# A change to a kernel

A Trainium2 kernel in Tile for eight cores. Each change is traced through the code before it is run; then its result is given, and at the end why.

## The inputs

From the reference program:

~~~python
kernel_name = 'mk_hybrid_d1_jaxref_r8_004daf'
~~~

The reference program's inputs, by name, type and shape, before any split over the cores:

~~~text
L0_attn_a_x: bfloat16 [4, 1024, 256]
L0_attn_a_w_qkv: bfloat16 [256, 768]
L0_attn_a_w_out: bfloat16 [256, 256]
L0_attn_a_ln_scale: bfloat16 [16]
L0_attn_a_ln_bias: bfloat16 [16]
L0_attn_b_delta: bfloat16 [256, 16, 1]
L0_attn_b_alpha: bfloat16 [256, 16, 1]
L0_attn_b_beta: bfloat16 [256, 16, 1]
L0_attn_b_gamma: bfloat16 [256, 16]
L0_ffn_gate_w: bfloat16 [16, 256]
L0_ffn_w1: bfloat16 [16, 352, 256]
L0_ffn_w2: bfloat16 [16, 256, 176]
L0_ffn_shared_w1: bfloat16 [704, 256]
L0_ffn_shared_w2: bfloat16 [256, 352]
~~~

## The kernel

This version passes the check below.

~~~python
import ml_dtypes
import numpy as np
import concourse.bass as bass
import concourse.tile as tile
from concourse import mybir
F32 = mybir.dt.float32
BF16 = mybir.dt.bfloat16
ACT = mybir.ActivationFunctionType
ALU = mybir.AluOpType
AX = mybir.AxisListType
GROUPS = [list(range(8))]
EPS = 1e-5
def input_shard_spec():
    return {}
def _tables():
    i = np.arange(128)
    ident = np.eye(128)
    same = (i[:, None] // 16) == (i[None, :] // 16)
    cen = ident - same / 16.0
    blk = same / 16.0
    hsel = ((i[:, None] // 16) == np.arange(8)[None, :]) / 16.0
    rep = (i[:, None] == (i[None, :] % 16)).astype(np.float64)
    even = ((i // 16) % 2 == 0).astype(np.float64)[:, None]
    tri = (i[None, :] >= i[:, None]).astype(np.float64)
    small = np.concatenate([ident, cen, blk, rep, even, 1 - even, hsel, tri], axis=1)
    inv = 1.0 / 10000.0 ** (np.arange(0, 16, 2, dtype=np.float32) / np.float32(16))
    ang = np.arange(1024, dtype=np.float32)[None, :] * inv[i % 8][:, None].astype(np.float32)
    sign = np.where((i % 16) < 8, -1.0, 1.0)[:, None]
    rope = np.concatenate([np.cos(ang), np.sin(ang) * sign], axis=1)
    return small.astype(ml_dtypes.bfloat16), rope.astype(ml_dtypes.bfloat16)
def kernel(tc: tile.TileContext, ins: dict, outs: list) -> None:
    nc = tc.nc
    x_in = ins["L0_attn_a_x"]
    wqkv = ins["L0_attn_a_w_qkv"]
    wout_in = ins["L0_attn_a_w_out"]
    out = outs[0]
    small_np, rope_np = _tables()
    small_d = nc.inline_tensor(small_np, name="tbl_small")
    rope_d = nc.inline_tensor(rope_np, name="tbl_rope")
    pid = nc.sync.partition_id()
    bat = pid % 4
    hf = pid // 4
    from contextlib import ExitStack
    with ExitStack() as st:
        cst = st.enter_context(tc.tile_pool(name="cst", bufs=1))
        wk = st.enter_context(tc.tile_pool(name="wk", bufs=2))
        pl = st.enter_context(tc.tile_pool(name="pl", bufs=4))
        ps = st.enter_context(tc.tile_pool(name="ps", bufs=1, space=bass.MemoryType.PSUM))
        dr = st.enter_context(tc.tile_pool(name="dr", bufs=1, space=bass.MemoryType.DRAM))
        def psum(tag, shape, dt=F32):
            return ps.tile(shape, dt, tag=tag, bufs={"s": 2, "f": 1, "o": 2}[tag], name="ps_" + tag)
        NOSYNC = mybir.DependencyInfo(mybir.DependencyClass.NoSync, mybir.DependencyReason.DATA)
        def behind(inst, earlier):
            tc.add_manual_dep(inst.ins, earlier.ins.name, NOSYNC, reason="issue order")
            return inst
        last = {}
        xb = cst.tile([128, 8, 256], BF16, name="xb")
        xv = x_in.rearrange("b (t p) d -> b p t d", p=128)
        for h in range(2):
            nc.sync.dma_start(
                out=xb[:, 4 * h : 4 * h + 4, :],
                in_=xv[bass.ds(bat, 1), :, 4 * h : 4 * h + 4, :].rearrange("o p t d -> (o p) t d"),
            )
            if h == 0:
                wsl = cst.tile([128, 2, 3, 128], BF16, name="wsl")
                wv = wqkv.rearrange("(k p) (s f c) -> f k p s c", p=128, s=3, f=2)
                for k in range(2):
                    nc.sync.dma_start(
                        out=wsl[:, k, :, :],
                        in_=wv[bass.ds(hf, 1), k, :, :, :].rearrange("o p s c -> (o p) s c"),
                    )
        small = cst.tile([128, 650], BF16, name="small")
        nc.scalar.dma_start(out=small[:], in_=small_d[:, :])
        rope = cst.tile([128, 2, 1024], BF16, name="rope")
        rv_ = rope_d[:, :].rearrange("p (s n) -> p s n", s=2)
        for c in range(2):
            nc.scalar.dma_start(out=rope[:, :, 512 * c : 512 * c + 512], in_=rv_[:, :, 512 * c : 512 * c + 512])
        ident, cen, blk, rep = (small[:, 128 * j : 128 * j + 128] for j in range(4))
        hsel = small[:, 514:522]
        tri = small[:, 522:650]
        lnp = cst.tile([128, 2], BF16, name="lnp")
        nc.vector.memset(lnp[:], 0.0)
        nc.gpsimd.dma_start(out=lnp[0:16, 0:1], in_=ins["L0_attn_a_ln_scale"][:].unsqueeze(1))
        nc.gpsimd.dma_start(out=lnp[0:16, 1:2], in_=ins["L0_attn_a_ln_bias"][:].unsqueeze(1))
        epst = cst.tile([128, 1], F32, name="epst")
        nc.vector.memset(epst[:], EPS)
        mhalf = cst.tile([128, 2], F32, name="mhalf")
        nc.vector.memset(mhalf[:], -0.5)
        nc.scalar.preload_act_table(ACT.Sqrt)
        w1 = ins["L0_ffn_w1"].rearrange("e o h -> (e o) h")
        w1T = cst.tile([128, 2, 5632], BF16, name="w1T")
        sw1T = cst.tile([128, 2, 704], BF16, name="sw1T")
        gwT = cst.tile([128, 2, 16], BF16, name="gwT")
        w2f = wk.tile([128, 16, 2, 176], BF16, name="w2f", tag="wide", bufs=2)
        w2n = wk.tile([128, 2, 22, 128], BF16, name="w2n", tag="wide", bufs=2)
        w2T = cst.tile([128, 22, 256], BF16, name="w2T")
        sw2f = cst.tile([128, 2, 384], BF16, name="sw2f")
        sw2T = cst.tile([128, 3, 256], BF16, name="sw2T")
        w1R = cst.tile([128, 2, 2, 6, 128], BF16, name="w1R")
        wout = cst.tile([128, 2, 256], BF16, name="wout")
        xres = cst.tile([128, 2, 2, 256], BF16, name="xres")
        dab = cst.tile([128, 2, 4, 16], BF16, name="dab")
        def load_weights():
            nc.gpsimd.memset(sw2f[:, :, 352:384], 0.0)
            nc.sync.dma_start_transpose(out=gwT[:], in_=ins["L0_ffn_gate_w"][:, :])
            nc.sync.dma_start_transpose(out=sw1T[:], in_=ins["L0_ffn_shared_w1"][:, :])
            nc.sync.dma_start(out=w2f[:], in_=ins["L0_ffn_w2"].rearrange("e (p k) i -> p e k i", k=2))
            nc.sync.dma_start(
                out=sw2f[:, :, 0:352], in_=ins["L0_ffn_shared_w2"].rearrange("(p k) i -> p k i", k=2)
            )
            for q in range(4):
                nc.sync.dma_start_transpose(
                    out=w1T[:, :, 1408 * q : 1408 * q + 1408], in_=w1[1408 * q : 1408 * q + 1408, :]
                )
            for k in range(2):
                nc.gpsimd.tensor_copy(out=w2n[:, k, 0:16, :], in_=w2f[:, :, k, 0:128])
                for kk in range(2):
                    nc.gpsimd.tensor_copy(
                        out=w2n[:, k, 16 + 3 * kk : 19 + 3 * kk, :].rearrange("p s (e j) -> p s e j", e=8),
                        in_=w2f[:, 8 * kk : 8 * kk + 8, k, 128:176].rearrange("p e (s j) -> p s e j", s=3),
                    )
            for k in range(2):
                nc.sync.dma_start_transpose(
                    out=sw2T[:, :, 128 * k : 128 * k + 128], in_=sw2f[:, k, :]
                )
                nc.sync.dma_start_transpose(
                    out=w2T[:, :, 128 * k : 128 * k + 128],
                    in_=w2n[:, k, :, :].rearrange("p t c -> p (t c)"),
                )
            for a in range(2):
                for tt in range(2):
                    for bb in range(2):
                        nc.sync.dma_start(
                            out=xres[64 * bb : 64 * bb + 64, a, tt, :],
                            in_=x_in[2 * tt + bb, bass.ds(pid * 64 + 512 * a, 64), :],
                        )
            nc.sync.dma_start(out=wout[:], in_=wout_in.rearrange("(k p) e -> p k e", p=128))
            for j, nm in enumerate(("delta", "alpha", "beta")):
                nc.sync.dma_start(
                    out=dab[:, :, j, :], in_=ins["L0_attn_b_" + nm].rearrange("(k p) n o -> p k (n o)", p=128)
                )
            nc.sync.dma_start(
                out=dab[:, :, 3, :], in_=ins["L0_attn_b_gamma"].rearrange("(k p) n -> p k n", p=128)
            )
        def load_weights2():
            w1Tv = w1T[:].rearrange("p k (e o) -> p k e o", e=16)
            for k in range(2):
                for g in range(2):
                    for kk in range(2):
                        o = 176 * g + 128
                        behind(nc.gpsimd.tensor_copy(
                            out=w1R[:, k, g, 3 * kk : 3 * kk + 3, :].rearrange("p s (e j) -> p s e j", e=8),
                            in_=w1Tv[:, k, 8 * kk : 8 * kk + 8, o : o + 48].rearrange("p e (s j) -> p s e j", s=3),
                        ), last["sq1"])
        def transposes_done():
            for d, src in (
                (0, w1T[:, 0, 0:5632:1408]), (4, w2T[:, 21, 0:256:128]), (6, sw2T[:, 2, 0:256:128]),
                (8, sw1T[:, 0, 0:1]), (9, gwT[:, 0, 0:1]),
            ):
                n = src.shape[1]
                behind(nc.gpsimd.tensor_copy(out=recv[0][:, 0, d : d + n], in_=src), last["sq0"])
        dg = cst.tile([128, 4, 2, 128], BF16, name="dg")
        def conv_kernel():
            sg2 = cst.tile([128, 2, 2, 16], F32, name="sg2")
            behind(nc.scalar.activation(out=sg2[:], in_=dab[:, :, 0:2, :], func=ACT.Tanh, scale=0.5), last["sil"])
            nc.gpsimd.tensor_scalar(out=sg2[:], in0=sg2[:], scalar1=0.5, scalar2=0.5, op0=ALU.mult, op1=ALU.add)
            pp = cst.tile([128, 2, 16], F32, name="pp")
            qq = cst.tile([128, 2, 16], F32, name="qq")
            ww = cst.tile([128, 4, 2, 16], F32, name="ww")
            nc.gpsimd.tensor_mul(out=pp[:], in0=sg2[:, :, 0, :], in1=sg2[:, :, 1, :])
            nc.gpsimd.tensor_scalar(out=qq[:], in0=pp[:], scalar1=-1.0, scalar2=1.0, op0=ALU.mult, op1=ALU.add)
            nc.gpsimd.tensor_mul(out=pp[:], in0=pp[:], in1=dab[:, :, 2, :])
            nc.gpsimd.tensor_mul(out=pp[:], in0=pp[:], in1=dab[:, :, 3, :])
            nc.gpsimd.tensor_scalar(out=ww[:, 0], in0=pp[:], scalar1=0.25, scalar2=None, op0=ALU.mult)
            for s in range(1, 4):
                nc.gpsimd.tensor_mul(out=ww[:, s], in0=ww[:, s - 1], in1=qq[:])
            kc = cst.tile([128, 4, 2], F32, name="kc")
            nc.vector.reduce_sum(out=kc[:], in_=ww[:], axis=AX.X)
            for s in range(4):
                for k in range(2):
                    nc.vector.tensor_scalar(
                        out=dg[:, s, k, :], in0=ident, scalar1=kc[:, s, k : k + 1], scalar2=None, op0=ALU.mult
                    )
        wsw = cst.tile([128, 2, 2, 128], BF16, name="wsw")
        gb = cst.tile([128, 2], F32, name="gb")
        ceng = cst.tile([128, 128], BF16, name="ceng")
        xn = xb
        evod = cst.tile([128, 2], F32, name="evod")
        nc.vector.tensor_copy(out=evod[:], in_=small[:, 512:514])
        xnT = cst.tile([128, 2, 1024], BF16, name="xnT")
        kT = cst.tile([128, 1024], BF16, name="kT")
        qT = cst.tile([128, 2, 1024], BF16, name="qT")
        vv = cst.tile([128, 8, 8, 17], BF16, name="vv")
        def prep_small():
            for k in range(2):
                sv = wsl[:, k, 0:2, :].rearrange("p s (h t j) -> p (s h) t j", t=2, j=8)
                dv = wsw[:, k, :, :].rearrange("p s (h t j) -> p (s h) t j", t=2, j=8)
                for t in range(2):
                    nc.gpsimd.tensor_copy(out=dv[:, :, t, :], in_=sv[:, :, 1 - t, :])
            warm = cst.tile([128, 512], BF16, name="warm")
            nc.vector.memset(warm[:], 0.0)
            wp = psum("f", [128, 512])
            for _ in range(18):
                nc.tensor.matmul(wp[:], lhsT=warm[:, 0:128], rhs=warm[:], start=True, stop=True)
            lnb = cst.tile([128, 128], BF16, name="lnb")
            nc.gpsimd.tensor_copy(out=lnb[:], in_=lnp[:, 0:1].to_broadcast([128, 128]))
            gbp = psum("o", [128, 130])
            nc.tensor.matmul(gbp[:, 0:128], lhsT=lnb[:], rhs=rep, start=True, stop=True)
            nc.tensor.matmul(gbp[:, 128:130], lhsT=rep, rhs=lnp[:], start=True, stop=True)
            nc.scalar.copy(out=gb[:], in_=gbp[:, 128:130])
            nc.vector.tensor_mul(out=ceng[:], in0=gbp[:, 0:128], in1=cen)
        wrk = [cst.tile([128, 4, 8], F32, name=f"wrk{c}") for c in range(2)]
        qf, sq, pcs, pgs, t12s = {}, {}, {}, {}, {}
        def ln_in(c):
            mv = cst.tile([128, 4, 2], F32, name=f"mvA{c}")
            sd = cst.tile([128, 4], F32, name=f"sdA{c}")
            for t in range(4):
                bs = pl.tile([128, 6], F32, name="bs")
                st_ = nc.vector.bn_stats(out=bs[:], in_=xb[:, 4 * c + t, :])
                if c == 1:
                    behind(st_, last["xnT0"])
                nc.vector.bn_aggr(out=mv[:, t, :], in_=bs[:])
            nc.scalar.activation(out=sd[:], in_=mv[:, :, 1], func=ACT.Sqrt, bias=epst[:])
            nc.vector.reciprocal(out=sd[:], in_=sd[:])
            if c == 1:
                nm = cst.tile([128, 4], F32, name="nmA")
                nc.vector.scalar_tensor_tensor(
                    out=nm[:], in0=mv[:, :, 0], scalar=-1.0, in1=sd[:], op0=ALU.mult, op1=ALU.mult
                )
            for t in range(4):
                xt_ = xb[:, 4 * c + t, :]
                if c == 0:
                    nc.vector.tensor_scalar(
                        out=xt_, in0=xt_, scalar1=mv[:, t, 0:1], scalar2=sd[:, t : t + 1],
                        op0=ALU.subtract, op1=ALU.mult,
                    )
                else:
                    nc.scalar.activation(
                        out=xt_, in_=xt_, func=ACT.Identity, scale=sd[:, t : t + 1], bias=nm[:, t : t + 1]
                    )
        def tr_in(c):
            pt = psum("o", [128, 2, 512], BF16)
            for k in range(2):
                for t in range(4):
                    nc.tensor.transpose(
                        pt[:, k, 128 * t : 128 * t + 128], xn[:, 4 * c + t, 128 * k : 128 * k + 128], ident
                    )
            nc.scalar.copy(out=xnT[:, 0, 512 * c : 512 * c + 512], in_=pt[:, 0])
            last[f"xnT{c}"] = nc.vector.tensor_copy(out=xnT[:, 1, 512 * c : 512 * c + 512], in_=pt[:, 1])
        def proj(c, s):
            cs = slice(512 * c, 512 * c + 512)
            pab = psum("s", [128, 2, 512])
            for w, W in enumerate((wsl, wsw)):
                for k in range(2):
                    nc.tensor.matmul(pab[:, w, :], lhsT=W[:, k, s, :], rhs=xnT[:, k, cs], start=k == 0, stop=k == 1)
            t12 = wk.tile([128, 2, 512], BF16, name="t12")
            nc.vector.tensor_mul(out=t12[:], in0=pab[:], in1=rope[:, :, cs])
            t12s[c, s] = t12
        def center(c, s, part):
            t12 = t12s[c, s]
            if part == 0:
                if s == 1:
                    pcg = psum("f", [128, 2, 512])
                    pcs[c, s], pgs[c, s] = pcg[:, 0, :], pcg[:, 1, :]
                else:
                    pcs[c, s], pgs[c, s] = psum("o", [128, 512])[:], psum("o", [128, 512])[:]
            o_, m_ = (pcs[c, s], cen) if part == 0 else (pgs[c, s], ceng[:])
            nc.tensor.matmul(o_, lhsT=m_, rhs=t12[:, 0], start=True, stop=False)
            nc.tensor.matmul(o_, lhsT=m_, rhs=t12[:, 1], start=False, stop=True)
            if part == 0:
                sq[c, s] = wk.tile([128, 512], BF16, name="sq")
                nc.scalar.activation(out=sq[c, s][:], in_=o_, func=ACT.Square)
        def scale_qk(c, s):
            cs = slice(512 * c, 512 * c + 512)
            pc, q_ = pcs[c, s], sq[c, s]
            nc.tensor.matmul(pc, lhsT=blk, rhs=q_[:], start=True, stop=True)
            if s == 1:
                hs = psum("s", [128, 32])
                for t in range(4):
                    nc.tensor.matmul(
                        hs[:, 8 * t : 8 * t + 8], lhsT=q_[:, 128 * t : 128 * t + 128], rhs=hsel, start=True, stop=True
                    )
            sig = wk.tile([128, 512], F32, name="sig")
            last[f"sqrt{c}"] = nc.scalar.activation(out=sig[:], in_=pc, func=ACT.Sqrt, bias=epst[:])
            if s == 1:
                dst = kT[:, cs]
            else:
                qfull = wk.tile([128, 512], BF16, name="qf")
                dst = qfull[:]
            nc.vector.scalar_tensor_tensor(
                out=dst, in0=sig[:], scalar=gb[:, 1:2], in1=pgs[c, s], op0=ALU.mult, op1=ALU.add
            )
            if s == 1:
                wf = wrk[c][:].rearrange("p t h -> p (t h)")
                nc.vector.tensor_scalar(out=wf, in0=hs[:], scalar1=EPS, scalar2=None, op0=ALU.add)
                nc.vector.tensor_mul(out=wf, in0=wf, in1=wf)
                nc.vector.reciprocal(out=wf, in_=wf)
            if s == 0:
                for g in range(2):
                    nc.vector.tensor_scalar(
                        out=qT[:, g, cs], in0=dst, scalar1=evod[:, g : g + 1], scalar2=None, op0=ALU.mult
                    )
        def values(c):
            pv = psum("f", [128, 4, 8, 16])
            for t in range(4):
                for k in range(2):
                    nc.tensor.matmul(
                        pv[:, t].rearrange("p h d -> p (h d)"),
                        lhsT=xnT[:, k, 512 * c + 128 * t : 512 * c + 128 * t + 128],
                        rhs=wsl[:, k, 2, :], start=k == 0, stop=k == 1,
                    )
            for t in range(4):
                nc.vector.tensor_mul(
                    out=vv[:, 4 * c + t, :, 0:16], in0=pv[:, t],
                    in1=wrk[c][:, t, :].unsqueeze(2).to_broadcast([128, 8, 16]),
                )
            nc.gpsimd.tensor_copy(out=vv[:, 4 * c : 4 * c + 4, :, 16], in_=wrk[c][:])
        def phase_a():
            ln_in(0)
            tr_in(0)
            proj(0, 1)
            proj(0, 0)
            ln_in(1)
            center(0, 1, 0)
            center(0, 1, 1)
            tr_in(1)
            scale_qk(0, 1)
            center(0, 0, 0)
            center(0, 0, 1)
            proj(1, 1)
            scale_qk(0, 0)
            proj(1, 0)
            center(1, 1, 0)
            center(1, 1, 1)
            center(1, 0, 0)
            scale_qk(1, 1)
            center(1, 0, 1)
            scale_qk(1, 0)
        recv = [cst.tile([128, 8, 64], BF16, name=f"recv{a}") for a in range(2)]
        aosrc = [cst.tile([128, 512], BF16, name=f"aosrc{a}") for a in range(2)]
        recvF = [cst.tile([128, 8, 512], BF16, name="recvF")] * 2
        fsrc = [cst.tile([128, 2, 256], BF16, name=f"fsrc{a}") for a in range(2)]
        def attention():
            ao, av = {}, {}
            pend, late = [], []
            def flush(p):
                P, a, G, m, qs = p
                if (a, G) not in av:
                    av[a, G] = psum("o", [128, 4, 4, 17])
                acc = av[a, G]
                for j in range(qs // 128, 4):
                    for r in range(4):
                        nc.tensor.matmul(
                            acc[:, j, r, :],
                            lhsT=P[:, r, 128 * j - qs : 128 * j - qs + 128],
                            rhs=vv[:, m, 2 * r + G, :],
                            start=(m == 0 and j == 0 and r == 0), stop=(m == 4 * a + 3), skip_group_check=True,
                        )
                if m == 4 * a + 3:
                    with tc.high_priority():
                        if G == 0:
                            ao[a] = wk.tile([128, 4, 8, 16], BF16, name="ao")
                        rd = wk.tile([128, 4, 4, 1], F32, name="rd")
                        nc.vector.reciprocal(out=rd[:], in_=acc[:, :, :, 16:17])
                        nc.vector.tensor_mul(
                            out=ao[a][:].rearrange("p j (r g) d -> p j r g d", g=2)[:, :, :, G, :],
                            in0=acc[:, :, :, 0:16], in1=rd[:].to_broadcast([128, 4, 4, 16]),
                        )
                    if G == 1:
                        late.append(a)
            def finish(a):
                with tc.high_priority():
                    pt = psum("o", [128, 512], BF16)
                    for j in range(4):
                        nc.tensor.transpose(
                            pt[:, 128 * j : 128 * j + 128], ao[a][:, j, :, :].rearrange("p h d -> p (h d)"), ident
                        )
                    nc.scalar.copy(out=aosrc[a][:], in_=pt[:])
                    alltoall(a)
            for a in range(2):
                for G in range(2):
                    for m in range(4 * a + 4):
                        qs = max(0, 128 * m - 512 * a)
                        N = 512 - qs
                        P = wk.tile([128, 4, 512], BF16, name="P", bufs=4)
                        sqb = wk.tile([128, 4, 512], BF16, name="sqb", bufs=3)
                        for h in range(2):
                            sc = psum("s", [128, 2, 512])
                            for i in range(2):
                                r = 2 * h + i
                                nc.tensor.matmul(
                                    sc[:, i, 0:N],
                                    lhsT=kT[32 * r : 32 * r + 32, 128 * m : 128 * m + 128],
                                    rhs=qT[32 * r : 32 * r + 32, G, 512 * a + qs : 512 * a + 512],
                                    start=True, stop=True,
                                )
                            nc.scalar.activation(
                                out=sqb[:, 2 * h : 2 * h + 2, 0:N], in_=sc[:, :, 0:N], func=ACT.Square
                            )
                        nc.vector.tensor_mul(out=P[:, 0:3, 0:N], in0=sqb[:, 0:3, 0:N], in1=sqb[:, 0:3, 0:N])
                        last[f"sq{a}"] = nc.gpsimd.tensor_mul(
                            out=P[:, 3, 0:N], in0=sqb[:, 3, 0:N], in1=sqb[:, 3, 0:N]
                        )
                        if m >= 4 * a:
                            nc.vector.tensor_mul(
                                out=P[:, 0:3, 0:128], in0=P[:, 0:3, 0:128],
                                in1=tri.unsqueeze(1).to_broadcast([128, 3, 128]),
                            )
                            last[f"sq{a}"] = nc.gpsimd.affine_select(
                                out=P[:, 3, 0:128], in_=P[:, 3, 0:128], pattern=[[1, 128]],
                                compare_op=ALU.is_ge, fill=0.0, base=0, channel_multiplier=-1,
                            )
                        if late:
                            finish(late.pop(0))
                        pend.append((P, a, G, m, qs))
                        if len(pend) > 3:
                            flush(pend.pop(0))
                        yield
            while pend:
                flush(pend.pop(0))
                yield
            finish(late.pop(0))
        def alltoall(a, between=lambda: None):
            with tc.collective(replica_groups=GROUPS, shared_outs=[recv[a][:]], sems=1) as cc:
                (sem,) = cc.sems
                inc = cc.remote_dma_broadcast_einops(
                    recv[a][:], aosrc[a][:], remote_sem=sem, rearrange="R p (S i) -> S p R i"
                )
                between()
                cc.wait_inc(sem, inc, acquire=[recv[a][:]])
        xt = [[cst.tile([128, 2, 256], F32, name=f"x{n}_{a}") for n in range(3)] for a in range(2)]
        def layernorm2(src, dst):
            mv = wk.tile([128, 2, 2], F32, name="mv")
            rs = wk.tile([128, 2], F32, name="rs")
            for t in range(2):
                bs = pl.tile([128, 6], F32, name="bs")
                nc.vector.bn_stats(out=bs[:], in_=src[:, t, :])
                nc.vector.bn_aggr(out=mv[:, t, :], in_=bs[:])
            nc.vector.tensor_scalar(out=rs[:], in0=mv[:, :, 1], scalar1=EPS, scalar2=None, op0=ALU.add)
            nc.gpsimd.tensor_tensor(out=rs[:], in0=rs[:], in1=mhalf[:], op=ALU.pow)
            for t in range(2):
                nc.vector.tensor_scalar(
                    out=dst[:, t, :], in0=src[:, t, :], scalar1=mv[:, t, 0:1], scalar2=rs[:, t : t + 1],
                    op0=ALU.subtract, op1=ALU.mult,
                )
        def transpose_tokens(xnn, dst, tag):
            pt = psum(tag, [128, 2, 2, 128], BF16)
            for tt in range(2):
                for k in range(2):
                    nc.tensor.transpose(pt[:, k, tt, :], xnn[:, tt, 128 * k : 128 * k + 128], ident)
            nc.scalar.copy(out=dst, in_=pt[:].rearrange("p k t c -> p k (t c)"))
        def outproj(a, tag):
            rv = recv[a][:].rearrange("p (h b) i -> p h (b i)", h=2)
            po = psum(tag, [128, 2, 256])
            for tt in range(2):
                for k in range(2):
                    nc.tensor.matmul(
                        po[:, tt, :], lhsT=rv[:, k, 128 * tt : 128 * tt + 128], rhs=wout[:, k, :],
                        start=k == 0, stop=k == 1,
                    )
            nc.vector.tensor_add(out=xt[a][0][:], in0=po[:], in1=xres[:, a])
        def ffn_prep(a, n, x, tag, res):
            xnn = wk.tile([128, 2, 256], BF16, name="xnn")
            layernorm2(x, xnn)
            xT = wk.tile([128, 2, 256], BF16, name="xT")
            yield
            transpose_tokens(xnn, xT[:], tag)
            res.append(xT)
            yield
            lg = psum(tag, [128, 2, 16])
            for tt in range(2):
                for k in range(2):
                    nc.tensor.matmul(
                        lg[:, tt, :], lhsT=xT[:, k, 128 * tt : 128 * tt + 128], rhs=gwT[:, k, :],
                        start=k == 0, stop=k == 1,
                    )
            cw = wk.tile([128, 2, 16], BF16, name="cw")
            l = wk.tile([128, 2, 16], F32, name="l")
            d = wk.tile([128, 2, 16], F32, name="d")
            m8 = wk.tile([128, 2, 8], F32, name="m8")
            th = wk.tile([128, 2, 16], F32, name="th")
            den = wk.tile([128, 2, 16], F32, name="den")
            ex = wk.tile([128, 2, 16], F32, name="ex")
            tot = wk.tile([128, 2, 1], F32, name="tot")
            nc.vector.tensor_copy(out=l[:], in_=lg[:])
            for tt in range(2):
                nc.vector.max(out=m8[:, tt, :], in_=l[:, tt, :])
            nc.vector.tensor_sub(out=d[:], in0=l[:], in1=m8[:, :, 0:1].to_broadcast([128, 2, 16]))
            nc.scalar.activation(out=th[:], in_=d[:], func=ACT.Tanh, scale=0.5)
            nc.vector.tensor_scalar(out=den[:], in0=th[:], scalar1=-1.0, scalar2=1.0, op0=ALU.mult, op1=ALU.add)
            nc.vector.reciprocal(out=den[:], in_=den[:])
            nc.vector.scalar_tensor_tensor(
                out=ex[:], in0=th[:], scalar=1.0, in1=den[:], op0=ALU.add, op1=ALU.mult
            )
            nc.vector.reduce_sum(out=tot[:], in_=ex[:], axis=AX.X)
            nc.vector.reciprocal(out=tot[:], in_=tot[:])
            nc.vector.tensor_tensor(
                out=d[:], in0=l[:], in1=m8[:, :, 5:6].to_broadcast([128, 2, 16]), op=ALU.is_ge
            )
            nc.vector.tensor_mul(out=ex[:], in0=ex[:], in1=d[:])
            nc.vector.tensor_mul(out=cw[:], in0=ex[:], in1=tot[:].to_broadcast([128, 2, 16]))
            yield
            pt = psum(tag, [16, 2, 128], BF16)
            for tt in range(2):
                nc.tensor.transpose(pt[:, tt, :], cw[:, tt, :], ident)
            ct = wk.tile([16, 256], BF16, name="ct")
            nc.scalar.copy(out=ct[:], in_=pt[:].rearrange("p t c -> p (t c)"))
            ctd = dr.tile([16, 256], BF16, name=f"ctd{a}{n}")
            nc.sync.dma_start(out=ctd[:], in_=ct[:])
            cbm = wk.tile([128, 16, 256], BF16, name="cbm", tag="wide", bufs=2)
            for q in range(2):
                nc.sync.dma_start(
                    out=cbm[:, 8 * q : 8 * q + 8, :],
                    in_=ctd[8 * q : 8 * q + 8, :].rearrange("e t -> (e t)").partition_broadcast(128).rearrange("p (e t) -> p e t", e=8),
                )
            cbr = wk.tile([128, 2, 256], BF16, name="cbr")
            for e8 in range(8):
                nc.sync.dma_start(
                    out=cbr[16 * e8 : 16 * e8 + 16, :, :],
                    in_=ctd[:].rearrange("(k e) t -> e k t", k=2)[e8, :, :].partition_broadcast(16),
                )
            res += [cbm, cbr]
            yield
        PAIRS = [[("s", 0), ("s", 1)]] + [[("m", 2 * e), ("m", 2 * e + 1)] for e in range(8)]
        PAIRS += [[("r", 2 * k), ("r", 2 * k + 1)] for k in range(3)] + [[("s", 2)]]
        def ffn(a, prep, x, dst, tags, hold, alt=False):
            xT = prep[0]
            oacc = psum("o", [128, 2, 256])
            pend = []
            left = [26]
            def down(p):
                pair, ac, _ = p
                for i, (kind, k) in enumerate(pair):
                    R = 96 if (kind, k) == ("s", 2) else 128
                    w2 = sw2T[0:R, k, :] if kind == "s" else w2T[:, k if kind == "m" else 16 + k, :]
                    for tt in range(2):
                        nc.tensor.matmul(
                            oacc[:, tt, :], lhsT=ac[0:R, i, 128 * tt : 128 * tt + 128], rhs=w2,
                            start=(left[0] == 26 and tt == 0), stop=(left[0] == 2), skip_group_check=True,
                        )
                    left[0] -= 1
            todo = []
            def combine(pair, ac, idx):
                eng = nc.gpsimd if alt and idx % 3 == 2 else nc.vector
                cbm, cbr = prep[1:]
                kind, k = pair[0]
                if kind == "m":
                    cb = cbm[:, k : k + 2, :]
                elif k == 2:
                    cb = cbr[:]
                else:
                    cb = cbr[:, k // 3 : k // 3 + 1, :].to_broadcast([128, 2, 256])
                cm = eng.tensor_mul(out=ac[:], in0=ac[:], in1=cb)
                if eng is nc.vector:
                    behind(cm, last["up"])
            for idx, pair in enumerate(PAIRS):
                n = len(pair)
                R = 96 if n == 1 else 128
                tags.append(tags.pop(0))
                gu = psum(tags[-1], [128, 2, 2, 256])
                for i, (kind, k) in enumerate(pair):
                    for g in range(2):
                        for kk in range(2):
                            if kind == "s":
                                w = sw1T[:, kk, 352 * g + 128 * k : 352 * g + 128 * k + R]
                            elif kind == "m":
                                w = w1T[:, kk, 352 * k + 176 * g : 352 * k + 176 * g + 128]
                            else:
                                w = w1R[:, kk, g, k, :]
                            nc.tensor.matmul(
                                gu[0:R, i, g, :], lhsT=w, rhs=xT[:, kk, :], start=kk == 0, stop=kk == 1
                            )
                sg = wk.tile([128, 2, 256], BF16, name="sg", bufs=3)
                last["sil"] = nc.scalar.activation(out=sg[0:R, 0:n], in_=gu[0:R, 0:n, 0, :], func=ACT.Silu)
                ac = wk.tile([128, 2, 256], BF16, name="ac", bufs=11)
                last["up"] = nc.vector.tensor_mul(out=ac[0:R, 0:n], in0=gu[0:R, 0:n, 1, :], in1=sg[0:R, 0:n])
                kind, k = pair[0]
                pend.append((pair, ac, idx))
                if pair[0][0] != "s":
                    todo.append((pair, ac, idx))
                if idx >= hold:
                    while todo:
                        combine(*todo.pop(0))
                for _ in range(2):
                    if pend and idx - pend[0][2] >= 2 and (pend[0][0][0][0] == "s" or idx >= hold):
                        down(pend.pop(0))
                yield
            while pend:
                down(pend.pop(0))
                yield
            def hp(v):
                return v.rearrange("p t (c k) -> p t k c", k=2)
            nc.vector.tensor_add(
                out=hp(dst), in0=oacc[:].rearrange("p t (k c) -> p t k c", k=2), in1=hp(x)
            )
        def conv(a, x, dst, tag):
            xnn = wk.tile([128, 2, 256], BF16, name="xnn")
            layernorm2(x, xnn)
            xp = wk.tile([128, 2, 448], BF16, name="xp")
            nc.gpsimd.memset(xp[:, :, 0:192], 0.0)
            yield
            transpose_tokens(xnn, xp[:, :, 192:448], tag)
            yield
            for tt in range(2):
                pc = psum(tag, [128, 256])
                smax = 2 * tt + 1
                for k in range(2):
                    for s in range(smax + 1):
                        o = (2 * tt - s + 3) * 64
                        nc.tensor.matmul(
                            pc[:, 128 * k : 128 * k + 128], lhsT=xp[:, k, o : o + 128], rhs=dg[:, s, k, :],
                            start=s == 0, stop=s == smax,
                        )
                sl = wk.tile([128, 256], F32, name="sl")
                nc.scalar.activation(out=sl[:], in_=pc[:], func=ACT.Silu)
                nc.vector.tensor_add(out=dst[:, tt, :], in0=sl[:], in1=x[:, tt, :])
        def gather(a):
            with tc.collective(replica_groups=GROUPS, shared_outs=[recvF[a][:]], sems=1) as cc:
                (sem,) = cc.sems
                inc = cc.remote_dma_broadcast_einops(
                    recvF[a][:], fsrc[a][:].rearrange("p t d -> p (t d)"), remote_sem=sem, repeat="R p c -> S p R c"
                )
                cc.wait_inc(sem, inc, acquire=[recvF[a][:]])
            rv = recvF[a][:].rearrange("p r (t d) -> p r t d", t=2)
            for bb in range(2):
                for tt in range(2):
                    nc.sync.dma_start(
                        out=out[2 * tt + bb, 512 * a : 512 * a + 512, :].rearrange("(r i) d -> i r d", i=64),
                        in_=rv[64 * bb : 64 * bb + 64, :, tt, :],
                    )
        def run(gen, n=None):
            k = 0
            while n is None or k < n:
                if next(gen, "end") == "end":
                    return False
                k += 1
            return True
        def prep_stage(a, n, tag, res):
            if n == 0:
                with tc.high_priority():
                    outproj(a, tag)
                gens = [ffn_prep(a, n, xt[a][0][:], tag, res)]
            else:
                gens = [conv(a, xt[a][1][:], xt[a][2][:], tag), ffn_prep(a, n, xt[a][2][:], tag, res)]
            for g in gens:
                more = True
                while more:
                    with tc.high_priority():
                        more = next(g, "end") != "end"
                    if more:
                        yield
        def weave(main, side, gaps):
            for g in gaps:
                run(main, g)
                run(side, 1)
        PEQ = {mybir.EngineType.PE}
        load_weights()
        with tc.manual_schedule(engines=PEQ):
            prep_small()
            phase_a()
            at = attention()
            run(at, 1)
            values(0)
            run(at, 1)
            values(1)
            run(at, 6)
            transposes_done()
            run(at, 6)
            r10, r11, r20, r21 = [], [], [], []
            p10 = prep_stage(0, 0, "f", r10)
            weave(at, p10, (1, 2, 1))
            tg = ["f"]
            f10 = ffn(0, r10, xt[0][0][:], xt[0][1][:], tg, 6)
            for _ in range(3):
                run(f10, 1)
                run(at, 1)
            run(p10)
            run(f10, 1)
            run(at, 1)
            load_weights2()
            run(f10, 1)
            run(at, 2)
            while run(at, 1):
                run(f10, 1)
            tg[:] = ["s", "f", "s"]
            p11 = prep_stage(1, 0, "o", r11)
            weave(f10, p11, (3, 3))
            conv_kernel()
            run(f10)
            f11 = ffn(1, r11, xt[1][0][:], xt[1][1][:], ["s", "f", "s"], 9, True)
            weave(f11, p11, (1,))
            p20 = prep_stage(0, 1, "o", r20)
            weave(f11, p20, (0, 2, 1))
            weave(f11, p11, (1,))
            weave(f11, p20, (3, 1, 4))
            run(f11)
            f20 = ffn(0, r20, xt[0][2][:], fsrc[0][:], ["s", "f", "s"], 5)
            run(p20)
            p21 = prep_stage(1, 1, "o", r21)
            weave(f20, p21, (0, 3, 1, 4, 1, 4))
            run(p21)
            run(f20)
            with tc.high_priority():
                gather(0)
            run(ffn(1, r21, xt[1][2][:], fsrc[1][:], ["s", "f", "s"], 5))
            gather(1)
~~~

## The check

Each version is built for the chip and then run in the instruction-level simulator with its race detector on. The run must end, and the outputs must be finite and agree with the reference within bounds. A version can fail by a data race, a semaphore race, a deadlock, NaN or inf, wrong values, a read of memory that it has not written, or a refusal by the build. The simulator fills memory that was never written with NaN and refuses most reads of bytes that still belong to an earlier tile. Tile gives a tile its slot at its first write; tiles of one tag take their slots in the order in which the code first writes them, while other ready work may be reordered; a deadlock over slots is found when the kernel is built.

## Change 1, to the kernel above

~~~diff
--- before.py
+++ after.py
@@ -178,7 +178,7 @@
             nc.vector.reduce_sum(out=kc[:], in_=ww[:], axis=AX.X)
             for s in range(4):
                 for k in range(2):
-                    nc.vector.tensor_scalar(
+                    nc.gpsimd.tensor_scalar(
                         out=dg[:, s, k, :], in0=ident, scalar1=kc[:, s, k : k + 1], scalar2=None, op0=ALU.mult
                     )
         wsw = cst.tile([128, 2, 2, 128], BF16, name="wsw")
@@ -222,22 +222,12 @@
                 nc.vector.bn_aggr(out=mv[:, t, :], in_=bs[:])
             nc.scalar.activation(out=sd[:], in_=mv[:, :, 1], func=ACT.Sqrt, bias=epst[:])
             nc.vector.reciprocal(out=sd[:], in_=sd[:])
-            if c == 1:
-                nm = cst.tile([128, 4], F32, name="nmA")
-                nc.vector.scalar_tensor_tensor(
-                    out=nm[:], in0=mv[:, :, 0], scalar=-1.0, in1=sd[:], op0=ALU.mult, op1=ALU.mult
-                )
             for t in range(4):
                 xt_ = xb[:, 4 * c + t, :]
-                if c == 0:
-                    nc.vector.tensor_scalar(
-                        out=xt_, in0=xt_, scalar1=mv[:, t, 0:1], scalar2=sd[:, t : t + 1],
-                        op0=ALU.subtract, op1=ALU.mult,
-                    )
-                else:
-                    nc.scalar.activation(
-                        out=xt_, in_=xt_, func=ACT.Identity, scale=sd[:, t : t + 1], bias=nm[:, t : t + 1]
-                    )
+                nc.vector.tensor_scalar(
+                    out=xt_, in0=xt_, scalar1=mv[:, t, 0:1], scalar2=sd[:, t : t + 1],
+                    op0=ALU.subtract, op1=ALU.mult,
+                )
         def tr_in(c):
             pt = psum("o", [128, 2, 512], BF16)
             for k in range(2):
@@ -309,13 +299,12 @@
                         lhsT=xnT[:, k, 512 * c + 128 * t : 512 * c + 128 * t + 128],
                         rhs=wsl[:, k, 2, :], start=k == 0, stop=k == 1,
                     )
-            for t in range(4):
-                nc.vector.tensor_mul(
-                    out=vv[:, 4 * c + t, :, 0:16], in0=pv[:, t],
-                    in1=wrk[c][:, t, :].unsqueeze(2).to_broadcast([128, 8, 16]),
-                )
+            nc.vector.tensor_mul(
+                out=vv[:, 4 * c : 4 * c + 4, :, 0:16], in0=pv[:],
+                in1=wrk[c][:].unsqueeze(3).to_broadcast([128, 4, 8, 16]),
+            )
             nc.gpsimd.tensor_copy(out=vv[:, 4 * c : 4 * c + 4, :, 16], in_=wrk[c][:])
-        def phase_a():
+        def phase_a0():
             ln_in(0)
             tr_in(0)
             proj(0, 1)
@@ -323,19 +312,26 @@
             ln_in(1)
             center(0, 1, 0)
             center(0, 1, 1)
+            center(0, 0, 0)
+            scale_qk(0, 1)
+            center(0, 0, 1)
+            scale_qk(0, 0)
             tr_in(1)
-            scale_qk(0, 1)
-            center(0, 0, 0)
-            center(0, 0, 1)
             proj(1, 1)
-            scale_qk(0, 0)
+        def phase_a1():
+            values(0)
             proj(1, 0)
+            yield
             center(1, 1, 0)
             center(1, 1, 1)
+            yield
             center(1, 0, 0)
             scale_qk(1, 1)
             center(1, 0, 1)
+            yield
             scale_qk(1, 0)
+            values(1)
+            yield
         recv = [cst.tile([128, 8, 64], BF16, name=f"recv{a}") for a in range(2)]
         aosrc = [cst.tile([128, 512], BF16, name=f"aosrc{a}") for a in range(2)]
         recvF = [cst.tile([128, 8, 512], BF16, name="recvF")] * 2
@@ -429,6 +425,26 @@
                 between()
                 cc.wait_inc(sem, inc, acquire=[recv[a][:]])
         xt = [[cst.tile([128, 2, 256], F32, name=f"x{n}_{a}") for n in range(3)] for a in range(2)]
+        I32 = mybir.dt.int32
+        def rsqrt(y, var):
+            v = wk.tile([128, 2], F32, name="rv")
+            z = wk.tile([128, 2], F32, name="rz")
+            nc.vector.tensor_scalar(out=v[:], in0=var, scalar1=EPS, scalar2=None, op0=ALU.add)
+            nc.vector.tensor_scalar(
+                out=z[:].bitcast(I32), in0=v[:].bitcast(I32), scalar1=1, scalar2=None, op0=ALU.logical_shift_right
+            )
+            nc.vector.tensor_scalar(
+                out=y[:].bitcast(I32), in0=z[:].bitcast(I32), scalar1=-1.0, scalar2=1597463007.0,
+                op0=ALU.mult, op1=ALU.add,
+            )
+            for _ in range(3):
+                nc.vector.tensor_mul(out=z[:], in0=y[:], in1=y[:])
+                nc.vector.scalar_tensor_tensor(
+                    out=z[:], in0=z[:], scalar=-0.5, in1=v[:], op0=ALU.mult, op1=ALU.mult
+                )
+                nc.vector.scalar_tensor_tensor(
+                    out=y[:], in0=z[:], scalar=1.5, in1=y[:], op0=ALU.add, op1=ALU.mult
+                )
         def layernorm2(src, dst):
             mv = wk.tile([128, 2, 2], F32, name="mv")
             rs = wk.tile([128, 2], F32, name="rs")
@@ -436,8 +452,7 @@
                 bs = pl.tile([128, 6], F32, name="bs")
                 nc.vector.bn_stats(out=bs[:], in_=src[:, t, :])
                 nc.vector.bn_aggr(out=mv[:, t, :], in_=bs[:])
-            nc.vector.tensor_scalar(out=rs[:], in0=mv[:, :, 1], scalar1=EPS, scalar2=None, op0=ALU.add)
-            nc.gpsimd.tensor_tensor(out=rs[:], in0=rs[:], in1=mhalf[:], op=ALU.pow)
+            rsqrt(rs, mv[:, :, 1])
             for t in range(2):
                 nc.vector.tensor_scalar(
                     out=dst[:, t, :], in0=src[:, t, :], scalar1=mv[:, t, 0:1], scalar2=rs[:, t : t + 1],
@@ -539,9 +554,9 @@
                             start=(left[0] == 26 and tt == 0), stop=(left[0] == 2), skip_group_check=True,
                         )
                     left[0] -= 1
-            todo = []
+            todo, done_at, flip = [], {}, iter(range(99))
             def combine(pair, ac, idx):
-                eng = nc.gpsimd if alt and idx % 3 == 2 else nc.vector
+                eng = nc.vector if alt and next(flip) % 2 else nc.gpsimd
                 cbm, cbr = prep[1:]
                 kind, k = pair[0]
                 if kind == "m":
@@ -576,15 +591,19 @@
                 last["up"] = nc.vector.tensor_mul(out=ac[0:R, 0:n], in0=gu[0:R, 0:n, 1, :], in1=sg[0:R, 0:n])
                 kind, k = pair[0]
                 pend.append((pair, ac, idx))
+                done_at[idx] = idx + 1
                 if pair[0][0] != "s":
                     todo.append((pair, ac, idx))
-                if idx >= hold:
-                    while todo:
+                    done_at[idx] = 99
+                for _ in range(2):
+                    if todo and idx >= hold:
+                        done_at[todo[0][2]] = idx + 1
                         combine(*todo.pop(0))
-                for _ in range(2):
-                    if pend and idx - pend[0][2] >= 2 and (pend[0][0][0][0] == "s" or idx >= hold):
+                    if pend and idx > done_at[pend[0][2]]:
                         down(pend.pop(0))
                 yield
+            while todo:
+                combine(*todo.pop(0))
             while pend:
                 down(pend.pop(0))
                 yield
@@ -657,35 +676,32 @@
         load_weights()
         with tc.manual_schedule(engines=PEQ):
             prep_small()
-            phase_a()
+            phase_a0()
             at = attention()
-            run(at, 1)
-            values(0)
-            run(at, 1)
-            values(1)
-            run(at, 6)
+            a1 = phase_a1()
+            weave(at, a1, (1, 1, 1, 1))
+            run(at, 4)
             transposes_done()
             run(at, 6)
             r10, r11, r20, r21 = [], [], [], []
             p10 = prep_stage(0, 0, "f", r10)
             weave(at, p10, (1, 2, 1))
             tg = ["f"]
-            f10 = ffn(0, r10, xt[0][0][:], xt[0][1][:], tg, 6)
-            for _ in range(3):
-                run(f10, 1)
-                run(at, 1)
+            f10 = ffn(0, r10, xt[0][0][:], xt[0][1][:], tg, 5, True)
+            run(f10, 1)
+            run(at, 2)
+            run(f10, 1)
+            run(at, 1)
             run(p10)
             run(f10, 1)
-            run(at, 1)
-            load_weights2()
-            run(f10, 1)
-            run(at, 2)
+            run(at, 3)
             while run(at, 1):
                 run(f10, 1)
+            load_weights2()
+            conv_kernel()
             tg[:] = ["s", "f", "s"]
             p11 = prep_stage(1, 0, "o", r11)
-            weave(f10, p11, (3, 3))
-            conv_kernel()
+            weave(f10, p11, (2, 3))
             run(f10)
             f11 = ffn(1, r11, xt[1][0][:], xt[1][1][:], ["s", "f", "s"], 9, True)
             weave(f11, p11, (1,))
@@ -694,7 +710,7 @@
             weave(f11, p11, (1,))
             weave(f11, p20, (3, 1, 4))
             run(f11)
-            f20 = ffn(0, r20, xt[0][2][:], fsrc[0][:], ["s", "f", "s"], 5)
+            f20 = ffn(0, r20, xt[0][2][:], fsrc[0][:], ["s", "f", "s"], 5, True)
             run(p20)
             p21 = prep_stage(1, 1, "o", r21)
             weave(f20, p21, (0, 3, 1, 4, 1, 4))
@@ -702,5 +718,5 @@
             run(f20)
             with tc.high_priority():
                 gather(0)
-            run(ffn(1, r21, xt[1][2][:], fsrc[1][:], ["s", "f", "s"], 5))
+            run(ffn(1, r21, xt[1][2][:], fsrc[1][:], ["s", "f", "s"], 5, True))
             gather(1)
~~~

### Trace

1. The hunks, in order.
 - `conv_kernel`: the eight `dg` writes move from VectorE to GpSimd.
 - `ln_in`: the ScalarE path with `nm` for c=1 goes; both halves normalise `xb` in place on VectorE.
 - `values`: four multiplies become one over `[128, 4, 8, 16]`, reading `pv` (tag "f").
 - `phase_a` splits into `phase_a0` and a generator `phase_a1` with four yields, reordering writes of tags "s", "f", "o".
 - `rsqrt`: new tiles `rv`, `rz`, used in `layernorm2` in place of the GpSimd pow.
 - `ffn`: `done_at` and `flip`; combines alternate between GpSimd and VectorE, and left-over combines run after the loop.
 - Main part: `weave(at, a1, (1, 1, 1, 1))`, a new f10 interleaving, `load_weights2` and `conv_kernel` moved, `alt=True` in more places.

2. `dg` on GpSimd: `ident`, `kc` and `dg` all lie in SBUF, so GpSimd's lack of a PSUM port does not matter. `kc` is written by `nc.vector.reduce_sum` before it, and Tile orders the two engines. Closed.

3. `ln_in(1)`: `mv` and `sd` are written by bn_aggr and reciprocal before `nc.vector.tensor_scalar` reads them. The in-place output has the same pattern as its input. `nm` has no remaining reader. Closed.

4. `values`: `vv[:, 4*c:4*c+4, :, 0:16]` has steps 136, 17, 1; `pv[:]` is 512 fp32, one bank; `wrk[c][:].unsqueeze(3)` broadcasts 4×8 to 4×8×16, which matches the per-t form. Only one input is in PSUM. The final `hp(dst)` add already uses three free dims that do not merge. Closed.

5. `rsqrt`: is the integer arithmetic safe in fp32? The shift acts on raw bits and is exact. The line `scalar1=-1.0, scalar2=1597463007.0` runs in fp32, exact only below 2^24 as the Trainium skill's VectorE page says. Near 1.6e9 the rounding is of the order of 64 to 128 units, against a mantissa of 2^23, so the seed moves by about 1e-5 relative, far below the seed's own few percent. The loop computes z=y², z=-0.5·z·v, y=(z+1.5)·y, which is the Newton step; three trips reach fp32 accuracy. `y` is first written through the bitcast, before any read. Closed as to values.

6. Slots of tag "o". The pool gives `{"s": 2, "f": 1, "o": 2}`. List the first writes in code order on the tensor queue.
 - o1: `gbp` in `prep_small`.
 - o2: `pt` in `tr_in(0)`.
 - o3: `pcs[0,0]` written by `center(0, 0, 0)`.
 - o4: `pgs[0,0]` written by `center(0, 0, 1)`.
 - o5: `pt` in `tr_in(1)`.
 In `phase_a0`, o3 takes the slot of `gbp` (read by the copy and `ceng`), and o4 that of `pt` (read by two copies). `scale_qk(0, 0)` comes before `tr_in(1)`, so o3 is finished on the tensor queue when o5 asks for a slot. This part runs.

7. Tags "s" and "f" in the same part: "s" goes pab(0,1), pab(0,0), `hs`, pab(1,1); each earlier tile is read by a VectorE operation whose inputs are already issued. "f" goes `wp`, `pcg`(0,1). "sq" has two slots and holds (0,1) and (0,0). No cycle here.

8. Now `weave(at, a1, (1, 1, 1, 1))`. `weave` runs `run(main, g)` and then `run(side, 1)`, so the order is at1, a1-1, at2, a1-2, at3, a1-3, at4, a1-4.
 - at1 (a=0, G=0, m=0, N=512): two `sc` on "s"; `pend` has 1.
 - a1-1: `values(0)` on "f", then `proj(1, 0)` on "s".
 - at2 (m=1, N=384): `pend` has 2.
 - a1-2: `center(1, 1, 0)` and `center(1, 1, 1)` on "f", after `pv` has been read.
 - at3 (m=2, N=256): `pend` has 3, and `len(pend) > 3` is false.
 - a1-3: `center(1, 0, 0)`, `scale_qk(1, 1)`, `center(1, 0, 1)`.
 - at4 (m=3, N=128): `pend` has 4.

9. What does a1-3 leave open? For s=0 the line is `pcs[c, s], pgs[c, s] = psum("o", [128, 512])[:], psum("o", [128, 512])[:]`. So `pcs[1,0]` is o6, in the slot of o4, and `pgs[1,0]` is o7, in the slot of o5. Both are written in a1-3. Their remaining accesses are in `scale_qk(1, 0)`: `nc.tensor.matmul(pc, lhsT=blk, ...)` into o6, the Sqrt reading `pc`, and the scalar_tensor_tensor reading `pgs[c, s]`. `scale_qk(1, 0)` stands after the third yield, in a1-4. Both "o" slots are thus held until a1-4.

10. Does at4 need an "o" slot? `if len(pend) > 3: flush(pend.pop(0))` fires with 4 entries. In `flush`, `(0, 0)` is not in `av`, so `av[a, G] = psum("o", [128, 4, 4, 17])` makes o8, and the first matmul into `acc[:, j, r, :]` is its first write. That write needs o6 or o7 released. Either release depends on work that itself depends on the `blk` matmul of `scale_qk(1, 0)`: o6 directly, and o7 through `sig`, which is the Sqrt of that matmul's result.

11. Could the `blk` matmul go ahead of the AV matmul? The whole section is inside `with tc.manual_schedule(engines=PEQ)` with `PEQ` the tensor engine, whose evident purpose is to keep tensor instructions in written order. The AV matmuls of at4 are written first and `blk` after them. So the tensor queue stops at the o8 write, waiting for a release that a later instruction of the same queue must enable. This is a cycle on every schedule.

12. Does the passing version avoid it? There `phase_a()` ends with `scale_qk(1, 0)` before `attention()` starts, so no "o" tile of the projection is open at the first flush. The cycle is new with the split.

13. Remaining places. f10 makes 1+1+1 trips, then 3 in the closing loop (24 of 27 attention yields are used before it), so it stops after idx 5. The "r" pairs at idx 9 to 11 read `w1R` after the moved `load_weights2`. `run(p10)` completes before idx 5, where the first combine reads `prep[1:]`. Downs wait for `idx > done_at`, so each follows its combine in code. GpSimd combines touch only `ac`, `cbm`, `cbr` in SBUF. No fault found here.

14. Weighing: the only fault found is the slot cycle on "o" in at4 against a1-4. It depends on no data or timing, and a slot deadlock is found when the kernel is built, so it would be met before any value is computed. The remaining doubt is whether the manual schedule lets the `blk` matmul overtake. The forecast is a deadlock.

Verdict before the run: it deadlocks (chance of passing: 6 in 100).

### Result

The version deadlocked.

~~~text
concourse.bass_interp.DeadlockException: Deadlock detected!
Tile ps_o_451 (needed by I-452, InstMatmult from kernel.py::349) is waiting for a slot of tag 'o' of pool 'ps' (bufs=2); all of that tag's slots are held by ps_o_417, ps_o_418.
If the tiles on a line above must be live at the same time, raise bufs= for their tag or give some of them another tag.
Core 0, ins I-453, InstMatmult from kernel.py::349 deadlocked waiting for instruction I-452, InstMatmult from kernel.py::349 to start in instruction I-453
Core 0, ins I-454, InstMatmult from kernel.py::349 deadlocked waiting for instruction I-453, InstMatmult from kernel.py::349 to start in instruction I-454
Core 0, ins I-456, InstMatmult from kernel.py::349 deadlocked waiting for instruction I-454, InstMatmult from kernels/tile_own_1
~~~

## Trying a fix

Steps 9 to 11 found this fault: `ps_o_451` is the `acc` of the first flush, I-452 its first matmul, and `ps_o_417`, `ps_o_418` are `pcs[1,0]` and `pgs[1,0]`. I-453 and I-454 queue behind it; the message is cut after them. `scale_qk(1, 0)` must precede at4.

~~~diff
--- before.py
+++ after.py
@@ -329,6 +329,6 @@
             scale_qk(1, 1)
             center(1, 0, 1)
-            yield
             scale_qk(1, 0)
+            yield
             values(1)
             yield
~~~

The `blk` matmul now precedes at4, so Sqrt and the final add free both "o" slots without a later tensor instruction. `values(1)` still follows `scale_qk(1, 1)`, which frees "f", and precedes the second half of attention. No tile or slot is added. In f11, hold 9 keeps eleven `ac` tiles live at idx 11, exactly its 11 buffers. The remaining risk is a fault hidden in `rsqrt` or the GpSimd combines. Chance of passing: 86 in 100.

The patched version passed the check.

The pass confirms that issuing `scale_qk(1, 0)` before at4 cures the fault for the check; the patched version was not run on a chip. It adds one ordering, placing that call's tensor work ahead of at4's, and gives up its interleaving after at4; the split and the other hunks stay. No run tested `rsqrt`, the merged multiply or the GpSimd combines alone.

## Why change 1 failed

The rule, from the code and the message: a new tile of a full tag may be first written only where at least one of the tag's slots gets its release without any later instruction of the same ordered queue. Here neither slot did. Tag "o" has two slots, and tensor instructions keep their written order here.

Before the change `phase_a()` issued `scale_qk(1, 0)` before `attention()` began, so no projection tile on "o" had a reader still to be issued at the first flush.

On a chip. The build stops while the instructions are being ordered, so no program exists and nothing reaches a chip.

The trace in hindsight. Steps 8 to 11 decided it, with the counts right: `pend` is 1, 2, 3, 4 over the trips, and only the fourth flushes. Step 11 inferred from "evident purpose" that the tensor queue keeps written order; the message, in which three matmuls of `flush` wait in a row, agrees. The pass of the patched version, which changes only the place of one yield, bears it out.

The 27 attention yields and six f10 trips of step 13 recount correctly. The patched version passes with `rsqrt`, the merged `values` multiply, the GpSimd combines and the moved `load_weights2` in place, so together they meet the check. The trace named no second fault, and the run showed none.

To carry over. When a straight phase is split into a generator and woven with another, list at each yield the tiles of a small PSUM tag whose last reader comes after it, and compare with the first trip on which the other generator writes a new tile of that tag, counting the delay of its pending list. The fault is there when the listed tiles, with those that the other generator itself still holds, fill every slot of the tag, and none of these slots gets its release without a later instruction of the same ordered queue.
